# A change to a kernel

A Trainium2 kernel in raw Bass. Each change is traced through the code before it is run; then its result is given, and at the end why.

## The inputs

From the reference program:

~~~python
kernel_name = 'mk_sandwich_d2_jaxref_r8_494bf6'
~~~

The reference program's inputs, by name, type and shape:

~~~text
L0_attn_video: float32 [8, 512, 128]
L0_attn_Wq: float32 [128, 128]
L0_attn_bq: float32 [128]
L0_attn_Wk: float32 [128, 128]
L0_attn_bk: float32 [128]
L0_attn_Wv: float32 [128, 128]
L0_attn_bv: float32 [128]
L0_attn_Wo: float32 [128, 128]
L0_attn_bo: float32 [128]
L0_attn_proj: float32 [32, 8]
L0_attn_W1: float32 [512, 128]
L0_attn_b1: float32 [512]
L0_attn_W2: float32 [128, 512]
L0_attn_b2: float32 [128]
L0_attn_g2: float32 [128]
L0_attn_be2: float32 [128]
L0_attn_g3: float32 [128]
L0_attn_be3: float32 [128]
L0_ffn_in_proj_w: float32 [384, 128]
L0_ffn_in_proj_b: float32 [384]
L0_ffn_out_proj_w: float32 [128, 128]
L0_ffn_out_proj_b: float32 [128]
L0_ffn_gate_w: float32 [8, 128]
L0_ffn_gate_b: float32 [8]
L0_ffn_expert_w: float32 [8, 128, 128]
L0_ffn_expert_b: float32 [8, 128]
L0_ffn_ln1_w: float32 [128]
L0_ffn_ln1_b: float32 [128]
L0_ffn_ln2_w: float32 [128]
L0_ffn_ln2_b: float32 [128]
L1_attn_Wq: float32 [128, 128]
L1_attn_Wk: float32 [128, 128]
L1_attn_Wv: float32 [128, 128]
L1_attn_Wo: float32 [128, 128]
L1_attn_We: float32 [16, 128]
L1_ffn_gate_W: float32 [8, 128]
L1_ffn_w1_e: float32 [8, 128, 512]
L1_ffn_w3_e: float32 [8, 128, 512]
L1_ffn_w2_e: float32 [8, 512, 128]
L1_ffn_w1_s: float32 [8, 128, 64]
L1_ffn_w3_s: float32 [8, 128, 64]
L1_ffn_w2_s: float32 [8, 64, 128]
~~~

## The kernel

This version passes the check below. Parts that the changes do not touch are left out, as marked.

~~~python
from contextlib import ExitStack
import concourse.bass as bass
from concourse import mybir
F32 = mybir.dt.float32
F32R = mybir.dt.float32r
BF16 = mybir.dt.bfloat16
I32, U32 = mybir.dt.int32, mybir.dt.uint32
ALU = mybir.AluOpType
ACT = mybir.ActivationFunctionType
AXX = mybir.AxisListType.X
RMAX = bass.bass_isa.ReduceOp.max
B, S, D = 8, 512, 128
P = 128
T = S // P
H, DH = 16, 8
# ... lines 16 to 23 left out
SCALE = DH ** -0.5
# ... lines 25 to 27 left out
        self.eng, self.sem, self.per, self.passed = eng, sem, per, passed
# ... lines 29 to 31 left out
    def do(self, ins):
        self.n += 1
        return ins.then_inc(self.sem, 1)
    def sync(self, but=0):
        self.eng.wait_ge(self.sem, self.b * self.per + (self.base + self.n - but))
# ... lines 37 to 84 left out
def performer_layer(nc, X, ident, w, consts, padded):
    ctx = ExitStack()
    with ctx:
        sems = []
        def sem(name):
            sems.append(ctx.enter_context(nc.semaphore("pf_" + name)))
            return sems[-1]
# ... lines 92 to 121 left out
        loaded, projected, init, half_ready = sem("loaded"), sem("projected"), sem("init"), sem("half_ready")
# ... lines 123 to 154 left out
        def _(sp):
# ... lines 156 to 159 left out
            sp.wait_ge(init, 1)
            for h in range(H):
                sp.dma_start(feats[h * DH:(h + 1) * DH, h * M:(h + 1) * M], w["projT"]).then_inc(projected, 16)
            for dst, src in loads:
                sp.dma_start(dst[:], src).then_inc(loaded, 16)
# ... lines 165 to 167 left out
        def _(pool):
            nc.gpsimd.memset(feats[:], 0.0).then_inc(init, 1)
            nc.gpsimd.memset(ones[:], 1.0).then_inc(init, 1)
            nc.gpsimd.memset(half[:], -0.5).then_inc(half_ready, 1)
            pool.wait_ge(half_ready, 1)
# ... lines 173 to 175 left out
            def body(i):
                pool.wait_ge(loaded, 16 * len(loads))
# ... lines 178 to 208 left out
        def _(dve):
# ... lines 210 to 231 left out
            def body(i):
# ... lines 233 to 242 left out
                dve.wait_ge(loaded, 16 * len(loads))
# ... lines 244 to 335 left out
            dve.wait_ge(init, 2)
            nc.vector.tensor_scalar_mul(feats[:], feats[:], DH ** -0.25).then_inc(init, 1)
            steps(dve, body)
        @block.scalar
        def _(act):
            act.wait_ge(first_loaded, 16 * len(first_loads))
            def body(i):
# ... lines 343 to 350 left out
                for L in lanes:
                    act.wait_ge(dg_ps[L], i + 1)
                    nc.scalar.activation(dgT[L][:], banks[L][0][0:64, :], ACT.Copy, scale=0.5 * DH ** -0.5).then_inc(dgT_ready[L], 1)
# ... lines 354 to 379 left out
                act.wait_ge(loaded, 16 * len(loads))
# ... lines 381 to 386 left out
        def _(pe):
            pe.wait_ge(first_loaded, 16 * len(first_loads))
            pe.wait_ge(init, 2)
# ... lines 390 to 394 left out
            def body(i):
# ... lines 396 to 410 left out
                pe.wait_ge(init, 3)
# ... lines 412 to 438 left out
                        last.then_inc(qpT_ps[L], 1)
                for L in lanes:
                    pe.wait_ge(kp_ready[L], i + 1)
                    for bank, left in ((banks[L][2], lambda t, g: v[L][:, t, 32 * g:32 * g + 32]), (banks[L][3], lambda t, g: ones[:])):
                        for t in range(T):
                            for g in range(4):
                                last = nc.tensor.matmul(bank[32 * g:32 * g + 32, 0:P], left(t, g),
                                                        kp[L][:, t, g * P:(g + 1) * P], start=t == 0, stop=t == T - 1)
                    last.then_inc(cm_ps[L], 1)
                for L in lanes:
                    pe.wait_ge(qpT_ready[L], i * T + 1)
                    for t in range(T):
                        last = nc.tensor.transpose(tile(banks[L][0], t), qp[L][:, t, 2 * P:3 * P], ident[:])
                    last.then_inc(qpT_ps[L], 1)
                for L in lanes:
                    pe.wait_ge(cm_ready[L], i + 1)
                    for k in range(2):
                        last = nc.tensor.transpose(tile(banks[L][3], k + 1), cm[L][:, k, :], ident[:])
                    last.then_inc(cx_ps[L], 1)
                for L in lanes:
                    pe.wait_ge(qpT_ready[L], i * T + 2)
                    for t in range(T):
                        last = nc.tensor.transpose(tile(banks[L][1], t), qp[L][:, t, 3 * P:4 * P], ident[:])
                    last.then_inc(qpT_ps[L], 1)
                for L in lanes:
                    pe.wait_ge(cx_ready[L], i + 1)
                    pe.wait_ge(qpT_ready[L], i * T + T)
                    for k in range(2):
                        for g in range(4):
                            last = nc.tensor.matmul(banks[L][k][32 * g:32 * g + 32, :], cx[L][:, k, 32 * g:32 * g + 32],
                                                    qpT[L][:, g, :], start=True, stop=True)
                    last.then_inc(nd_ps[L], 1)
                pe.wait_ge(loaded, 16 * len(loads))
                for L in lanes:
                    pe.wait_ge(oT_ready[L], i + 1)
                    for t in range(T):
                        last = nc.tensor.matmul(tile(banks[L][2], t), tile(oT[L], t), wo[:], start=True, stop=True)
                    last.then_inc(wo_ps[L], 1)
                for L in lanes:
                    pe.wait_ge(x1_ready[L], i + 1)
                    transposed(banks[L][3], x1[L], x1T_ps[L])
                for L in lanes:
                    pe.wait_ge(x1T_ready[L], i + 1)
                    for c in range(FC):
                        nc.tensor.matmul(banks[L][c][:], tile(w1, c), x1T[L][:], start=True, stop=True).then_inc(h_ps[L], 1)
                for L in lanes:
                    pe.wait_ge(h_ready[L], i * FC + FC)
                    for t in range(T):
                        for c in range(FC):
                            last = nc.tensor.matmul(tile(banks[L][0], t), hT[L][:, c, t * P:(t + 1) * P], w2[:, c, :],
                                                    start=c == 0, stop=c == FC - 1)
                    last.then_inc(w2_ps[L], 1)
            steps(pe, body)
GH = 4
NG = H // GH
CE = D // 8
HIGH, LOW = (1, 2), (0, 3)
def attention_layer(nc, X, Y, ident, w, consts, causal):
    layer = "rope_" if causal else "ctx_"
# ... lines 498 to 504 stand in the diff
    NL = 2 if causal else 4
    NS = 48 if causal else 96
    STEPS = 2 * H
    if causal:
        STATS, AGGR, EPS_STEP, OFFSETS, NORM = 0, 1, 2, 4, 5
        AT = {"yT": 8, "v": 11, "rT": 14, "q": 16, "k": 18, "o0": 2, "o1": 9, "oT": 12, "wo": 21}
        TURN = 6
    else:
        STATS, AGGR, EPS_STEP, OFFSETS, NORM = 0, 1, 2, 4, 5
        AT = {"yT": 8, "q": 11, "k": 13, "c": 15, "v": 18, "o0": 2, "o1": 10, "oT": 17, "wo": 21}
    MULTIPLY, STATS2 = 1, 23
    AGGR2, EPS2, OFFSETS2, NORM2 = STATS2 + 1, STATS2 + 2, STATS2 + 4, STATS2 + 6
    ctx = ExitStack()
    with ctx:
        sb = lambda name, shape, dt=F32: ctx.enter_context(nc.sbuf_tensor(layer + name, shape, dt))
        sems = []
        def sem(name):
            sems.append(ctx.enter_context(nc.semaphore(layer + name)))
            return sems[-1]
        ps = lambda name, n: ctx.enter_context(nc.psum_tensor(layer + name, [P, n], F32))
        s_bank = [ps(f"s{k}", 512) for k in range(SR)]
        side_bank = [ps(f"side{k}", 512) for k in range(SIDE)]
        st_bank = [ps("st0", 1024), ps("st1", 512 if causal else 1024)]
        o_bank = ps("out", 512)
        if causal:
            width = [S - P * c for c in range(T)]
            place = [(0, 0), (0, 512), (1, 0), (0, 896)]
            units, order = [1024, 256], [[0, 1, 3], [2]]
        else:
            width = [S] * T
            place = [(0, 0), (0, 512), (1, 0), (1, 512)]
            units, order = [1024, 1024], [[0, 1], [2, 3]]
        PW = sum(units)
        at = lambda c: (units[0] if place[c][0] else 0) + place[c][1]
        kst, qst = sb("kst", [KM, NG, GH, S], F32R), sb("qst", [KM, NG, GH, S], F32R)
        probs = [sb(f"probs{k}", [P, GH, PW]) for k in range(2)]
        vaug = [sb(f"vaug{k}", [P, 2, T, GH, 32]) for k in range(2)]
        V = sb("V", [P, B * T, D])
        nm = sb("nm", [P, NG, GH * T])
        cut, cutT = sb("cut", [P, 2, GH * T], F32R), sb("cutT", [P, 32], F32R)
        if causal:
            maskf, maskb, identb = sb("maskf", [P, P]), sb("maskb", [P, P], BF16), sb("identb", [P, P], BF16)
        wq, wk, wv, wo = (sb(n, [P, D]) for n in ("wq", "wk", "wv", "wo"))
        loads = [(wq, w["WqT"]), (wk, w["WkT"]), (wv, w["WvT"])]
        out_loads = [(wo, w["WoT"])]
        yT, qk4 = sb("yT", [P, S]), sb("qk4", [P, 4, S], F32R)
        stats, mv, rstd, nb = sb("stats", [P, T, 6]), sb("mv", [P, B, T, 2]), sb("rstd", [P, B, T]), sb("nb", [P, B, T])
        half = sb("half", [P, T])
        if causal:
            bq, bk, bv = sb("bq", [P, 1]), sb("bk", [P, 1]), sb("bv", [P, D])
            cos, sin = sb("cos", [P, T, D]), sb("sin", [P, T, D])
            bo, gain, shift = sb("bo", [P, D]), sb("gain", [P, D]), sb("shift", [P, D])
            loads += [(bq, w["bq"]), (bk, w["bk"]), (cos, consts["rope_cos"]), (sin, consts["rope_sin"]), (bv, w["bv"])]
            out_loads += [(bo, w["out_proj_b"]), (gain, w["ln1_w"]), (shift, w["ln1_b"])]
            turned, rot, rT, yb = sb("turned", [P, T, D]), sb("rot", [P, T, D]), sb("rT", [P, S]), sb("yb", [P, T, D])
            tokens = lambda c: Y[:, c * T:(c + 1) * T, :]
        else:
            we, c4, y = sb("we", [P, CE]), sb("c4", [CE, 4, S], F32R), sb("y", [P, T, D])
            loads += [(we, w["WeT"])]
            tokens = lambda c: y[:]
# ... lines 565 to 572 stand in the diff
        mh_ready, ml_ready, mT_ready = sem("mh_ready"), sem("ml_ready"), sem("mT_ready")
        m_stored, m_loaded, placed = sem("m_stored"), sem("m_loaded"), sem("placed")
        dve_steps, pool_steps = sem("dve_steps"), sem("pool_steps")
        var_ready, rstd_ready, nb_ready, y_ready, rot_ready = sem("var_ready"), sem("rstd_ready"), sem("nb_ready"), sem("y_ready"), sem("rot_ready")
        yT_ps, yT_ready, rT_ps, rT_ready = sem("yT_ps"), sem("yT_ready"), sem("rT_ps"), sem("rT_ready")
        qk_ps, high_ready, low_ready, stored = sem("qk_ps"), sem("high_ready"), sem("low_ready"), sem("stored")
        v_ps, v_ready, c_ps, c_high, c_low = sem("v_ps"), sem("v_ready"), sem("c_ps"), sem("c_high"), sem("c_low")
        kept, o_ps, o_used, oT_ps, oT_ready = sem("kept"), sem("o_ps"), sem("o_used"), sem("oT_ps"), sem("oT_ready")
        wo_ps, yb_ready, r_ready = sem("wo_ps"), sem("yb_ready"), sem("r_ready")
        var2_ready, rstd2_ready, nb2_ready, z_ready, done = sem("var2_ready"), sem("rstd2_ready"), sem("nb2_ready"), sem("z_ready"), sem("done")
        def group(b, g):
            return b + g // NG, g % NG
        within = lambda b: 0 <= b < B
        tile = lambda ap, t: ap[:, t * P:(t + 1) * P]
        by_token = lambda bank: bank[:].rearrange("p (t d) -> p t d", t=T)
        rounds = range(-2, B + 1)
        ring, side = [], []
        for b in rounds:
            for h in range(STEPS):
                to, tg = group(b, h // 8 + 2)
                if within(to):
                    ring += [("s", to, tg * GH * T + h % 8 * 2 + k) for k in range(2)]
                for name, step in AT.items():
                    own = b - 1 if name in ("o0", "o1", "oT", "wo") else b + 2
                    if step == h and within(own):
                        (side if SIDE else ring).append((name, own, 0))
        spot = {use: n for uses in (ring, side) for n, use in enumerate(uses)}
        assert len(spot) == len(ring) + len(side) == B * (GH * NG * T + len(AT))
        def bank(name, b, k=0):
            return side_bank[0] if SIDE and name != "s" else s_bank[spot[name, b, k] % SR]
        ctx.callback(clear, nc, sems)
        block = ctx.enter_context(nc.Block())
        @block.sync
        def _(sp):
            for dst, src in loads:
                sp.dma_start(dst[:], src).then_inc(loaded, 16)
            if causal:
                sp.dma_start(maskf[:], consts["causal"]).then_inc(masks_loaded, 16)
            for dst, src in out_loads:
                sp.dma_start(dst[:], src).then_inc(out_loaded, 16)
            def copies(dst, rows):
                for k, part in ((0, 0), (2, 1), (4, 2)):
                    sp.dma_start(dst[k:k + 2].rearrange("k p s -> p k s"), rows[:, part:part + 2].bitcast(F32)).then_inc(stored, 16)
            def store_halves(c):
                sp.wait_ge(low_ready, c * 2 + 2)
                copies(halves[c], qk4[:])
                if not causal:
# ... lines 620 to 627 stand in the diff
                    src = contexts[b, 3 * side:3 * side + 3].rearrange("r c t -> (r c) t").unsqueeze(1).broadcast_to([3 * CE, GH, S])
                    sp.dma_start(side_tile[3 * DH:3 * DH + 3 * CE, g].bitcast(F32), src).then_inc(stack[g], 16)
            def store_guard(b, g):
                sp.wait_ge(mT_ready, b * NG + g + 1)
                sp.dma_start(guards[g], cutT[:].bitcast(F32)).then_inc(m_stored, 16)
            def load_guard(b, g):
                sp.wait_ge(m_stored, (b * NG + g + 1) * 16)
                blocks = guards[g].rearrange("(k n) i -> n k i", k=P // 32)
                for part in range(2):
                    src = blocks[part * GH * T:(part + 1) * GH * T].unsqueeze(0)
                    dst = qst[KS + part:KS + part + 1, g].rearrange("o j (t k i) -> o (j t) k i", t=T, i=32)
                    sp.dma_start(dst.bitcast(F32), src).then_inc(m_loaded, 16)
            store_halves(0)
            sp.wait_ge(stored, NS)
            for g in range(3):
                load_stack(0, g, qst, 0)
                load_stack(0, g, kst, 1)
            store_halves(1)
            store_guard(0, 0)
            load_guard(0, 0)
            for b in range(B):
                for g in range(NG):
                    ahead, nxt = group(b, g + 3), group(b, g + 1)
                    if within(ahead[0]):
                        if ahead[1] == 0:
                            sp.wait_ge(stored, (ahead[0] + 1) * NS)
                        if b * NG + g > 0:
                            sp.wait_ge(st_ready, (b * NG + g) * GH * 2)
                        load_stack(*ahead, qst, 0)
                    if within(nxt[0]):
                        if b * NG + g > 0:
                            sp.wait_ge(m_loaded, (b * NG + g) * 32)
                        store_guard(*nxt)
                        load_guard(*nxt)
                    if within(ahead[0]):
                        load_stack(*ahead, kst, 1)
                    if g == 2 and within(b + 2):
                        store_halves(b + 2)
        @block.gpsimd
        def _(pool):
# ... lines 668 to 680 stand in the diff
                nc.gpsimd.tensor_tensor(rstd[:, c], mv[:, c, :, 1], half[:], ALU.pow).then_inc(rstd_ready, 1)
            def inverse_root2(a):
                pool.wait_ge(var2_ready, a + 1)
                nc.gpsimd.tensor_tensor(rstd2[:], mv2[:, :, 1], half[:], ALU.pow).then_inc(rstd2_ready, 1)
            def turn(c, k):
                if c == 0 and k == 0:
                    pool.wait_ge(loaded, 16 * len(loads))
                if k == 0:
                    pool.wait_ge(y_ready, c + 1)
                    pair = lambda ap: ap.rearrange("p t (k two) -> p (t k) two", two=2)
                    for m in range(2):
                        ch.do(nc.gpsimd.tensor_tensor(pair(turned[:])[:, :, m], pair(tokens(c))[:, :, 1 - m], pair(sin[:])[:, :, m], ALU.mult))
                if k == 1:
                    if c:
                        pool.wait_ge(rT_ps, c)
                    ch.do(nc.gpsimd.tensor_tensor(rot[:], tokens(c), cos[:], ALU.mult))
                if k == 2:
                    ch.sync()
                    nc.gpsimd.tensor_tensor(rot[:], rot[:], turned[:], ALU.add).then_inc(rot_ready, 1)
            def with_bias(a):
                if a == 0:
                    pool.wait_ge(out_loaded, 16 * len(out_loads))
                else:
                    pool.wait_ge(r_ready, a)
                nc.gpsimd.tensor_tensor(yb[:], Y[:, a * T:(a + 1) * T, :], bc(bo[:], T), ALU.add).then_inc(yb_ready, 1)
            def finish(a, k):
                if k == 0:
                    pool.wait_ge(z_ready, a + 1)
                if causal:
                    if k == 0:
                        ch.do(nc.gpsimd.tensor_tensor(z[:], z[:], bc(gain[:], T), ALU.mult))
                    else:
                        ch.sync()
                        nc.gpsimd.tensor_tensor(Y[:, a * T:(a + 1) * T, :], z[:], bc(shift[:], T), ALU.add).then_inc(done, 1)
                elif k == 0:
                    x = X[:, a * T:(a + 1) * T, :]
                    nc.gpsimd.tensor_tensor(x, x, z[:], ALU.add).then_inc(done, 1)
            def place_values(b, hf):
                pool.wait_ge(v_ready, b + 1)
                if b:
                    pool.wait_ge(pv_done, ((b - 1) * NG + 2 * hf + 2) * T)
                for s in range(2):
                    h0 = (2 * hf + s) * GH
                    src = V[:, b * T:(b + 1) * T, h0 * DH:(h0 + GH) * DH].rearrange("p t (j d) -> p t j d", d=DH)
                    last = nc.gpsimd.tensor_copy(vaug[hf][:, s, :, :, 9 * s:9 * s + DH], src)
                last.then_inc(placed, 1)
            def hide_future(b, n):
                pool.wait_ge(p_ready, (b * H + n) * 2 + 2)
                row = probs[n // GH % 2][:, n % GH]
                for blocks in (row[:, 0:1024].rearrange("p (two w) -> p two w", two=2)[:, :, 0:P],
                               row[:, 896:896 + 2 * P].rearrange("p (two w) -> p two w", two=2)):
                    last = nc.gpsimd.affine_select(blocks, blocks, [[0, 2], [1, P]], compare_op=ALU.is_ge, fill=0.0,
                                                   base=0, channel_multiplier=-1)
# ... lines 734 to 739 stand in the diff
                    if within(b):
                        if h in (0, 8):
                            place_values(b, h // 8)
                        if causal and h % 2 == 1:
                            hide_future(b, h // 2)
                    if within(c):
                        if h == EPS_STEP and c >= 2:
                            inverse_root(c)
                        if causal and TURN <= h < TURN + 3:
                            turn(c, h - TURN)
                    if within(a):
                        if h == 15 and causal:
                            with_bias(a)
                        if h == EPS2:
                            inverse_root2(a)
                        if h == NORM2:
                            finish(a, 0)
                        if h == NORM2 + 1:
                            finish(a, 1)
        @block.vector
        def _(dve):
            ch = Chain(dve, dve_steps, 0, None)
            ch.start(0)
            if causal:
                dve.wait_ge(masks_loaded, 16)
                nc.vector.tensor_copy(maskb[:], maskf[:])
                nc.vector.tensor_copy(identb[:], ident[:]).then_inc(masks_ready, 1)
            def moments(c, k):
                if k == 0:
                    for t in range(T):
                        last = nc.vector.bn_stats(stats[:, t, :], X[:, c * T + t, :])
                    ch.do(last)
                if k == 1:
                    ch.sync()
                    for t in range(T):
                        last = nc.vector.bn_aggr(mv[:, c, t, :], stats[:, t, :])
                    ch.do(last)
                if k == 2:
                    ch.sync()
                    nc.vector.tensor_scalar_add(mv[:, c, :, 1], mv[:, c, :, 1], EPS).then_inc(var_ready, 1)
            def offsets(c):
                dve.wait_ge(rstd_ready, c + 1)
                nc.vector.scalar_tensor_tensor(nb[:, c], mv[:, c, :, 0], -1.0, rstd[:, c], ALU.mult, ALU.mult).then_inc(nb_ready, 1)
            def low_half(c, k):
                dve.wait_ge(high_ready, c * 2 + k + 1)
                src, high = bank("k" if k else "q", c), qk4[:, HIGH[k]].bitcast(F32)
                if causal:
                    low = nc.vector.scalar_tensor_tensor(qk4[:, LOW[k]], src[:], bk[:] if k else bq[:], high, ALU.add, ALU.subtract)
                else:
                    low = nc.vector.scalar_tensor_tensor(qk4[:, LOW[k]], src[:], 1.0 if k else SCALE, high, ALU.mult, ALU.subtract)
                low.then_inc(low_ready, 1)
            def low_context(c, k):
                dve.wait_ge(c_high, c * 2 + 2)
                nc.vector.scalar_tensor_tensor(c4[:, LOW[k]], bank("c", c)[0:CE, :], 1.0 if k else 0.1, c4[:, HIGH[k]].bitcast(F32),
                                               ALU.mult, ALU.subtract).then_inc(c_low, 1)
            def keep_values(c):
                dve.wait_ge(v_ps, c + 1)
                nc.vector.tensor_tensor(V[:, c * T:(c + 1) * T, :], by_token(bank("v", c)), bc(bv[:], T), ALU.add).then_inc(v_ready, 1)
            def heads(a, hf):
                return bank(f"o{hf}", a)[:].rearrange("p (t j k) -> p t j k", t=T, k=32)
            def sums(a, hf):
                dve.wait_ge(o_ps, a * 2 + hf + 1)
                for s in range(2):
                    last = nc.vector.reciprocal(rc[:, hf, s], heads(a, hf)[:, :, :, 9 * s + DH])
                ch.do(last)
            def weighted(a, hf):
                ch.sync()
                for s in range(2):
                    h0 = (2 * hf + s) * GH
                    dst = o[:, :, h0 * DH:(h0 + GH) * DH].rearrange("p t (j d) -> p t j d", d=DH)
                    last = nc.vector.tensor_tensor(dst, heads(a, hf)[:, :, :, 9 * s:9 * s + DH], each(rc[:, hf, s], DH), ALU.mult)
                last.then_inc(o_used, 1)
            def with_input(a):
                dve.wait_ge(wo_ps, a + 1)
                dve.wait_ge(yb_ready, a + 1)
                if a:
                    dve.wait_ge(z_ready, a)
                nc.vector.tensor_tensor(r[:], by_token(bank("wo", a)), yb[:], ALU.add).then_inc(r_ready, 1)
            def moments2(a, k):
                if k == 0:
                    dve.wait_ge(r_ready, a + 1)
                    for t in range(T):
                        last = nc.vector.bn_stats(stats2[:, t, :], r[:, t, :])
                    ch.do(last)
                if k == 1:
                    ch.sync()
                    for t in range(T):
                        last = nc.vector.bn_aggr(mv2[:, t, :], stats2[:, t, :])
                    ch.do(last)
                if k == 2:
                    ch.sync()
                    nc.vector.tensor_scalar_add(mv2[:, :, 1], mv2[:, :, 1], EPS).then_inc(var2_ready, 1)
            def offsets2(a):
                dve.wait_ge(rstd2_ready, a + 1)
                nc.vector.scalar_tensor_tensor(nb2[:], mv2[:, :, 0], -1.0, rstd2[:], ALU.mult, ALU.mult).then_inc(nb2_ready, 1)
            def largest(b, g, j, t):
                n = (g * GH + j) * T + t
                dve.wait_ge(s_ready, b * 64 + n + 1)
                keys = P * (t + 1) if causal else S
                nc.vector.tensor_reduce(nm[:, g, j * T + t:j * T + t + 1], bank("s", b, n)[:, 0:keys], AXX, ALU.max,
                                        negate=True).then_inc(s_used, 1)
            def cut_guard(b, g, step):
                n = b * NG + g
                if step == 0:
                    dve.wait_ge(s_used, b * 64 + (g + 1) * GH * T)
                    if n:
                        dve.wait_ge(mT_ready, n)
                    nc.vector.tensor_copy(cut[:, 0], nm[:, g]).then_inc(mh_ready, 1)
                if step == 1:
                    dve.wait_ge(mh_ready, n + 1)
                    nc.vector.tensor_tensor(cut[:, 1], nm[:, g], cut[:, 0].bitcast(F32), ALU.subtract).then_inc(ml_ready, 1)
                if step == 2:
                    dve.wait_ge(ml_ready, n + 1)
                    if n:
                        dve.wait_ge(m_stored, n * 16)
                    nc.vector.transpose(cutT[:].bitcast(F32), cut[:].rearrange("p h n -> p (h n)").bitcast(F32)).then_inc(mT_ready, 1)
            for c in range(2):
                for k in range(3):
                    moments(c, k)
# ... lines 859 to 865 stand in the diff
                    g, j, u = h // 8, h // 2 % GH, h % 2
                    ahead, nxt = group(b, g + 2), group(b, g + 1)
                    for t in (2 * u, 2 * u + 1):
                        if within(ahead[0]):
                            largest(*ahead, j, t)
                        if within(nxt[0]) and j == 0:
                            cut_guard(*nxt, t)
                    if within(c):
                        if c >= 2 and STATS <= h < STATS + 3:
                            moments(c, h - STATS)
                        if c >= 2 and h == OFFSETS:
                            offsets(c)
                        if h == AT["q"] + 1:
                            low_half(c, 0)
                        if h == AT["k"] + 1:
                            low_half(c, 1)
                        if not causal and h == AT["c"] + 1:
                            low_context(c, 0)
                            low_context(c, 1)
                        if causal and h == AT["v"]:
                            keep_values(c)
                    if within(a):
                        for hf in range(2):
                            if h == AT[f"o{hf}"]:
                                sums(a, hf)
                            if h == AT[f"o{hf}"] + MULTIPLY:
                                weighted(a, hf)
                        if causal and h == AT["wo"]:
                            with_input(a)
                        if STATS2 <= h < STATS2 + 3:
                            moments2(a, h - STATS2)
                        if h == OFFSETS2:
                            offsets2(a)
        @block.scalar
        def _(act):
            def normalise(c):
                act.wait_ge(nb_ready, c + 1)
                if c and not causal:
                    act.wait_ge(yT_ps, c)
                for t in range(T):
                    last = nc.scalar.activation(tokens(c)[:, t, :], X[:, c * T + t, :], ACT.Identity, scale=rstd[:, c, t:t + 1],
                                                bias=nb[:, c, t:t + 1])
                last.then_inc(y_ready, 1)
            def keep_turned(c):
                act.wait_ge(yT_ps, c + 1)
                nc.scalar.activation(yT[:], bank("yT", c)[:], ACT.Copy).then_inc(yT_ready, 1)
            def keep_rotated(c):
                act.wait_ge(rT_ps, c + 1)
                nc.scalar.activation(rT[:], bank("rT", c)[:], ACT.Copy).then_inc(rT_ready, 1)
            def high_half(c, k):
                act.wait_ge(qk_ps, c * 2 + k + 1)
                if c:
                    act.wait_ge(stored, c * NS)
                src = bank("k" if k else "q", c)
                if causal:
                    high = nc.scalar.activation(qk4[:, HIGH[k]], src[:], ACT.Identity, bias=bk[:] if k else bq[:])
                else:
                    high = nc.scalar.activation(qk4[:, HIGH[k]], src[:], ACT.Identity, scale=1.0 if k else SCALE)
                high.then_inc(high_ready, 1)
            def high_context(c):
# ... lines 926 to 928 left out
                for k, scale in ((0, 0.1), (1, 1.0)):
                    nc.scalar.activation(c4[:, HIGH[k]], bank("c", c)[0:CE, :], ACT.Copy, scale=scale).then_inc(c_high, 1)
# ... lines 931 to 933 left out
            def exponentials(b, n, u):
                if n % GH == 0 and u == 0 and b * NG + n // GH >= 2:
                    act.wait_ge(pv_done, (b * NG + n // GH - 1) * T)
# ... lines 937 to 939 left out
            def keep_out(b, hf):
                act.wait_ge(pv_done, (b * NG + 2 * hf + 2) * T)
# ... lines 942 to 957 left out
            for b in rounds:
                c, a = b + 2, b - 1
                for h in range(STEPS):
                    if within(b):
                        exponentials(b, h // 2, h % 2)
                    if h == 0 and c == 0:
                        act.wait_ge(loaded, 16 * len(loads))
# ... lines 965 to 991 left out
        def _(pe):
            pe.wait_ge(loaded, 16 * len(loads))
            if causal:
                pe.wait_ge(masks_ready, 1)
            def vacated(name, b, k=0):
# ... lines 997 to 1000 left out
                before, b, k = side[n] if alone else ring[n]
# ... lines 1002 to 1023 left out
                    last = nc.tensor.transpose(tile(bank("yT", c), t), tokens(c)[:, t, :], ident[:])
                last.then_inc(yT_ps, 1)
            def turn_rotated(c):
                pe.wait_ge(rot_ready, c + 1)
                vacated("rT", c)
                for t in range(T):
                    last = nc.tensor.transpose(tile(bank("rT", c), t), rot[:, t, :], ident[:])
                last.then_inc(rT_ps, 1)
            def project(c, k):
                if causal:
                    pe.wait_ge(rT_ready, c + 1)
                else:
                    pe.wait_ge(yT_ready, c + 1)
                vacated("k" if k else "q", c)
                nc.tensor.matmul(bank("k" if k else "q", c)[:], (wk if k else wq)[:], (rT if causal else yT)[:], start=True, stop=True
                                 ).then_inc(qk_ps, 1)
            def project_values(c):
                pe.wait_ge(yT_ready, c + 1)
                vacated("v", c)
                for t in range(T):
                    last = nc.tensor.matmul(tile(bank("v", c), t), tile(yT, t), wv[:], start=True, stop=True)
                last.then_inc(v_ps, 1)
            def project_context(c):
                vacated("c", c)
                nc.tensor.matmul(bank("c", c)[0:CE, :], we[:], yT[:], start=True, stop=True).then_inc(c_ps, 1)
            def turn_out(a, hf):
                pe.wait_ge(kept, a * 2 + hf + 1)
                vacated(f"o{hf}", a)
                for t in range(T):
                    last = nc.tensor.transpose(tile(bank(f"o{hf}", a), t), oe[:, hf, t * P:(t + 1) * P], ident[:])
                last.then_inc(o_ps, 1)
            def turn_back(a):
                pe.wait_ge(o_used, a * 2 + 2)
                vacated("oT", a)
                for t in range(T):
                    last = nc.tensor.transpose(tile(bank("oT", a), t), o[:, t, :], ident[:])
                last.then_inc(oT_ps, 1)
            def project_out(a):
                if a == 0:
                    pe.wait_ge(out_loaded, 16 * len(out_loads))
                pe.wait_ge(oT_ready, a + 1)
                vacated("wo", a)
                for t in range(T):
                    last = nc.tensor.matmul(tile(bank("wo", a), t), tile(oT, t), wo[:], start=True, stop=True)
                last.then_inc(wo_ps, 1)
            def score(b, g, j, t):
                n = (g * GH + j) * T + t
                if j == 0 and t == 0:
                    pe.wait_ge(stack[g], (b + 1) * NL * 16)
                vacated("s", b, n)
                keys = P * (t + 1) if causal else S
                out = bank("s", b, n)
                last = nc.tensor.matmul(out[:, 0:keys], qst[0:KS, g, j, t * P:(t + 1) * P], kst[0:KS, g, j, 0:keys],
                                        start=True, stop=not causal)
                if causal:
                    last = nc.tensor.matmul(out[:, keys - P:keys], identb[:], maskb[:], start=False, stop=True)
                last.then_inc(s_ready, 1)
            def scores_by_key(b, g, j, u):
                n = b * H + g * GH + j
                if j == 0 and u == 0:
# ... lines 1084 to 1089 stand in the diff
                                            qst[:, g, j, S - width[c]:S], start=True, stop=True)
                last.then_inc(st_ready, 1)
            def weigh_values(b, g, c):
                if c == 0:
                    if causal:
                        pe.wait_ge(masked, (b * NG + g + 1) * GH)
# ... lines 1096 to 1102 stand in the diff
                s = g % 2
                for j in range(GH):
                    last = nc.tensor.matmul(o_bank[32 * j:32 * j + 32, S - width[c]:S], vaug[g // 2][:, s, c, j, :],
                                            probs[s][:, j, at(c):at(c) + width[c]],
                                            start=s == 0 and c == 0, stop=s == 1 and c == T - 1)
                last.then_inc(pv_done, 1)
            for b in rounds:
                c, a = b + 2, b - 1
                for h in range(STEPS):
                    g, j, u = h // 8, h // 2 % GH, h % 2
                    ahead, behind = group(b, g + 2), group(b, g - 1)
                    if within(ahead[0]):
                        score(*ahead, j, 2 * u)
                    if within(b):
                        scores_by_key(b, g, j, u)
                    if within(ahead[0]):
                        score(*ahead, j, 2 * u + 1)
                    if within(behind[0]) and (j and u == 0 or j == GH - 1):
                        weigh_values(*behind, j - 1 + u)
                    if within(c):
                        if h == AT["yT"]:
                            turn_tokens(c)
                        if causal and h == AT["rT"]:
                            turn_rotated(c)
                        if h == AT["q"]:
                            project(c, 0)
                        if h == AT["k"]:
                            project(c, 1)
                        if not causal and h == AT["c"]:
                            project_context(c)
                        if h == AT["v"]:
                            project_values(c)
                    if within(a):
                        for hf in range(2):
                            if h == AT[f"o{hf}"]:
                                turn_out(a, hf)
                        if h == AT["oT"]:
                            turn_back(a)
                        if h == AT["wo"]:
                            project_out(a)
def shift_logits(nc, ch, lg, red):
    ch.do(nc.vector.tensor_reduce(red[:, :, 0], lg[:], AXX, ALU.max))
    ch.sync()
    return nc.vector.tensor_tensor(lg[:], lg[:], each(red[:, :, 0], NE), ALU.subtract)
def normalise_gates(nc, ch, lg, red):
    ch.do(nc.vector.tensor_reduce(red[:, :, 1], lg[:], AXX, ALU.add))
    ch.sync()
    ch.do(nc.vector.reciprocal(red[:, :, 0], red[:, :, 1]))
    ch.sync()
    ch.do(nc.vector.tensor_tensor(lg[:], lg[:], each(red[:, :, 0], NE), ALU.mult))
    ch.sync()
def choose(nc, ch, k, probs, order, tmp, red, hot):
    left = probs if k == 0 else tmp
    ch.do(nc.vector.tensor_reduce(red[:, :, 0], left[:], AXX, ALU.max))
    ch.sync()
    ch.do(nc.vector.tensor_tensor(hot[:, k], left[:], each(red[:, :, 0], NE), ALU.is_equal))
    ch.sync()
    ch.do(nc.vector.tensor_tensor(hot[:, k], hot[:, k], bc(order[:], probs.shape[1]), ALU.mult))
    ch.sync()
    ch.do(nc.vector.tensor_reduce(red[:, :, 1], hot[:, k], AXX, ALU.max))
# ... lines 1163 to 1173 left out
def gate_tokens(nc, SRC, ident, w, consts, GATES, prefix, experts=None, halves=None, values=None):
    ctx = ExitStack()
    with ctx:
# ... lines 1177 to 1180 left out
        def sem(name):
            sems.append(ctx.enter_context(nc.semaphore(prefix + name)))
            return sems[-1]
# ... lines 1184 to 1203 left out
        loaded, half_ready, passed, dve_steps = sem("loaded"), sem("half_ready"), sem("passed"), sem("dve_steps")
# ... lines 1205 to 1214 left out
        def _(sp):
            for dst, src in loads:
                sp.dma_start(dst[:], src).then_inc(loaded, 16)
# ... lines 1218 to 1225 left out
        def _(pool):
            nc.gpsimd.memset(half[:], -0.5).then_inc(half_ready, 1)
            pool.wait_ge(half_ready, 1)
# ... lines 1229 to 1254 left out
        def _(dve):
            ch = Chain(dve, dve_steps, PER, passed)
            with dve.Fori(0, IT) as i:
# ... lines 1258 to 1278 left out
                dve.wait_ge(loaded, 16 * len(loads))
# ... lines 1280 to 1310 left out
        def _(pe):
            with pe.Fori(0, IT) as i:
# ... lines 1313 to 1317 left out
                pe.wait_ge(loaded, 16 * len(loads))
# ... lines 1319 to 1342 left out
def mixture_layer(nc, X, Y, ident, w, consts):
    ctx = ExitStack()
    with ctx:
# ... lines 1346 to 1349 left out
        def sem(name):
            sems.append(ctx.enter_context(nc.semaphore("mo_" + name)))
            return sems[-1]
# ... lines 1353 to 1364 left out
        loaded, half_ready, passed = sem("loaded"), sem("half_ready"), sem("passed")
# ... lines 1366 to 1372 left out
        def _(sp):
# ... lines 1374 to 1376 left out
            for dst, src in loads:
                sp.dma_start(dst[:], src).then_inc(loaded, 16)
        @block.gpsimd
        def _(pool):
            nc.gpsimd.memset(half[:], -0.5).then_inc(half_ready, 1)
            pool.wait_ge(half_ready, 1)
            with pool.Fori(0, B // LANES) as i:
# ... lines 1384 to 1388 left out
                pool.wait_ge(loaded, 16 * len(loads))
# ... lines 1390 to 1469 left out
def routed_layer(nc, X, ident, w, consts, out, padded):
# ... lines 1471 to 1483 left out
    with ctx:
        sems = []
        def sem(name):
            sems.append(ctx.enter_context(nc.semaphore("sw_" + name)))
            return sems[-1]
# ... lines 1489 to 1496 left out
        upper, before, same, ones = (sb(n, [P, P], BF16) for n in ("upper", "before", "same", "ones"))
# ... lines 1498 to 1517 left out
        first_loaded, tables_loaded, ids_loaded, half_ready = sem("first_loaded"), sem("tables_loaded"), sem("ids_loaded"), sem("half_ready")
        tables_ready, ones_ready, ids_ready = sem("tables_ready"), sem("ones_ready"), sem("ids_ready")
# ... lines 1520 to 1579 left out
        def _(pe):
# ... lines 1581 to 1594 left out
            def ranks(g):
                pe.wait_ge(mask_ready, g + 1)
                if g == 0:
                    pe.wait_ge(tables_ready, 3)
                    pe.wait_ge(ones_ready, 1)
# ... lines 1600 to 1761 left out
        def _(pool):
            nc.gpsimd.memset(half[:], -0.5).then_inc(half_ready, 1)
            nc.gpsimd.memset(ones[:], 1.0).then_inc(ones_ready, 1)
            pool.wait_ge(half_ready, 1)
# ... lines 1766 to 2018 left out
def layouts(i):
# ... lines 2020 to 2036 left out
    order = np.arange(D).reshape(H, DH).T.reshape(-1)
# ... lines 2038 to 2058 left out
    d["hsel"] = (r[:, None] // DH == np.arange(32)[None]).astype(f)
    d["bmask"] = ((r[:, None] % 32) // DH == r[None] // M).astype(f)
# ... lines 2061 to 2063 left out
    same = e[:, None] == e[None]
# ... lines 2065 to 2072 left out
    inv = 1.0 / 10000.0 ** (np.arange(0, DH, 2, dtype=f) / f(DH))
# ... lines 2074 to 2077 left out
    d["rope_sin"] = full(np.stack([-sin, sin], axis=-1).reshape(S, DH))
# ... lines 2079 to 2091 left out
~~~

## The check

Each version is built for the chip and then run in the instruction-level simulator with its race detector on. The run must end, and the outputs must be finite and agree with the reference within bounds. A version can fail by a data race, a semaphore race, a deadlock, NaN or inf, wrong values, a read of memory that it has not written, or a refusal by the build. The simulator fills memory that was never written with NaN and refuses most reads of bytes that still belong to an earlier tile. The race detector takes semaphore waits and drains, with what follows from them, as order. Queue order serves between TensorE's matmuls and transposes, except in the row-tile case below; on another engine it does not order a compute instruction's write after an earlier compute instruction's read, whatever the distance. It also counts as data races, when nothing orders them, two engines on one PSUM bank and 32-partition quadrant, reads included; two matmuls from different row tiles of one tiling mode into one bank and quadrant; and two Pool instructions in which different Q7 cores both read or both write the same 16 partitions, the cores being counted from each operand's start partition. A wait on an engine's compute instruction covers its earlier compute instructions. Most reads of SBUF or PSUM bytes last written under another tensor's name are refused, padding included.

## Change 1, to the kernel above

~~~diff
--- before.py
+++ after.py
@@ -498,7 +498,7 @@
     halves = nc.dram_tensor(layer + "halves", [B, 6, D, S], F32, kind="Internal").ap()
     contexts = None if causal else nc.dram_tensor(layer + "contexts", [B, 6, CE, S], F32, kind="Internal").ap()
     guards = nc.dram_tensor(layer + "guards", [NG, P, 32], F32, kind="Internal").ap()
-    KS = 3 * DH if causal else 3 * (DH + CE)
+    KS = 96
     KM = KS + 2
     SR = 3
     SIDE = 1 if causal else 0
@@ -565,8 +565,8 @@
         oe, rc = sb("oe", [P, 2, S]), sb("rc", [P, 2, 2, T, GH])
         o, oT, r, z = sb("o", [P, T, D]), sb("oT", [P, S]), sb("r", [P, T, D]), sb("z", [P, T, D])
         stats2, mv2, rstd2, nb2 = sb("stats2", [P, T, 6]), sb("mv2", [P, T, 2]), sb("rstd2", [P, T]), sb("nb2", [P, T])
-        loaded, out_loaded, ones_ready, half_ready = sem("loaded"), sem("out_loaded"), sem("ones_ready"), sem("half_ready")
-        init, masks_loaded, masks_ready, masked = sem("init"), sem("masks_loaded"), sem("masks_ready"), sem("masked")
+        loaded, out_loaded, k_clear, half_ready = sem("loaded"), sem("out_loaded"), sem("k_clear"), sem("half_ready")
+        q_clear, init, masks_loaded, masks_ready, masked = sem("q_clear"), sem("init"), sem("masks_loaded"), sem("masks_ready"), sem("masked")
         stack = [sem(f"stack_loaded{g}") for g in range(NG)]
         s_ready, s_used = sem("s_ready"), sem("s_used")
         st_ready, p_ready, pv_done = sem("st_ready"), sem("p_ready"), sem("pv_done")
@@ -620,8 +620,8 @@
                     sp.wait_ge(c_low, c * 2 + 2)
                     copies(contexts[c], c4[:])
             def load_stack(b, g, side_tile, side):
-                if b == 0 and side == 1:
-                    sp.wait_ge(ones_ready, g + 1)
+                if b == 0:
+                    sp.wait_ge(k_clear if side else q_clear, g + 1)
                 src = halves[b, 3 * side:3 * side + 3].rearrange("r (d n) t -> (r d) n t", n=H)[:, g * GH:(g + 1) * GH]
                 sp.dma_start(side_tile[0:3 * DH, g].bitcast(F32), src).then_inc(stack[g], 16)
                 if not causal:
@@ -668,13 +668,6 @@
             ch = Chain(pool, pool_steps, 0, None)
             ch.start(0)
             nc.gpsimd.memset(half[:], -0.5).then_inc(half_ready, 1)
-            for k in range(2):
-                ch.do(nc.gpsimd.memset(vaug[k][:], 0.0))
-            ch.sync()
-            for k in range(2):
-                for s in range(2):
-                    last = nc.gpsimd.memset(vaug[k][:, s, :, :, 9 * s + DH], 1.0)
-            last.then_inc(init, 1)
             pool.wait_ge(half_ready, 1)
             def inverse_root(c):
                 pool.wait_ge(var_ready, c + 1)
@@ -734,6 +727,18 @@
                 last.then_inc(masked, 1)
             inverse_root(0)
             inverse_root(1)
+            for g in range(NG):
+                nc.gpsimd.memset(kst[0:KS, g].bitcast(F32), 0.0).then_inc(k_clear, 1)
+            for k in range(2):
+                ch.do(nc.gpsimd.memset(vaug[k][:], 0.0))
+            ch.sync()
+            for k in range(2):
+                for s in range(2):
+                    ch.do(nc.gpsimd.memset(vaug[k][:, s, :, :, 9 * s + DH], 1.0))
+            ch.sync()
+            pool.wait_ge(k_clear, NG)
+            nc.gpsimd.memset(kst[KS:KM].bitcast(F32), 1.0).then_inc(init, 1)
+            pool.wait_ge(init, 1)
             for b in rounds:
                 c, a = b + 2, b - 1
                 for h in range(STEPS):
@@ -859,7 +864,7 @@
             offsets(0)
             offsets(1)
             for g in range(NG):
-                nc.vector.memset(kst[KS // 32 * 32:KM, g].bitcast(F32), 1.0).then_inc(ones_ready, 1)
+                nc.vector.memset(qst[0:KS, g].bitcast(F32), 0.0).then_inc(q_clear, 1)
             for b in rounds:
                 c, a = b + 2, b - 1
                 for h in range(STEPS):
@@ -1084,6 +1089,8 @@
                     pe.wait_ge(m_loaded, (b * NG + g + 1) * 32)
                 if n:
                     pe.wait_ge(p_ready, n * 2 + u - 1)
+                elif u == 0:
+                    pe.wait_ge(init, 1)
                 for c in order[u]:
                     lo = place[c][1]
                     last = nc.tensor.matmul(st_bank[u][:, lo:lo + width[c]], kst[:, g, j, c * P:(c + 1) * P],
@@ -1096,7 +1103,6 @@
                     else:
                         pe.wait_ge(p_ready, (b * NG + g + 1) * GH * 2)
                     if g % 2 == 0:
-                        pe.wait_ge(init, 1)
                         pe.wait_ge(placed, b * 2 + g // 2 + 1)
                         if b * 2 + g // 2:
                             pe.wait_ge(kept, b * 2 + g // 2)
~~~

### Trace

1. Hunks in order.
   - `KS` becomes 96 in both layers, so `KM` is 98. It was 24/26 (causal) and 72/74 (context). `kst`, `qst` and every slice by `KS` move.
   - Semaphore `ones_ready` is dropped; `k_clear` and `q_clear` are added; `init` stays.
   - `load_stack` waits for `k_clear` or `q_clear` at `g + 1` whenever `b == 0`.
   - The early `vaug` memsets leave the head of Pool's stream.
   - After `inverse_root(1)` Pool gets four `kst[0:KS, g]` zero memsets, the `vaug` memsets, the memset of `kst[KS:KM]` to 1.0 and a wait on `init`.
   - DVE's memset of `kst` to 1.0 becomes a zero memset of `qst[0:KS, g]`.
   - `scores_by_key` waits `init` at `n == 0`, `u == 0`; `weigh_values` loses that wait.

2. Shapes and space. `kst` is `[98, 4, 4, 512]` in 4-byte elements: 4·4·512·4 = 32,768 bytes a partition, as before, since only the partition count grew. Ninety-eight partitions fit in 128. Space does not change.

3. Operands. `kst[0:96, g]` and `qst[0:96, g]` start at partition 0. `kst[96:98]` starts at 96, a quadrant start. All are SBUF, reached by Pool or DVE through `.bitcast(F32)`, the form that the replaced memset used on the same tile. The score matmul contracts 96 rows and the transposed score 98, both starting at row 0; outputs keep their shapes and banks.

4. Does each row of the contraction hold written data? Causal, `b = 0`, `g = 0`: the DMA fills rows 0..23 (`3 * DH`), and the memsets leave 24..95 at zero in both tiles. Context: rows 0..23 and 24..71 come by DMA, 72..95 are zero. Later batches rewrite only the DMA rows, so the zeros persist. Rows 96 and 97 of `qst` come from `load_guard` through `KS + part`, and of `kst` from the 1.0 memset, which covers all `g`, `j` and columns. The extra products are 0·0, so the scores keep their values, and the guard rows still add ones times the cut.

5. Could a stack DMA land before the zero memset beneath it? Trips on SP: `load_stack(0, 0..2, qst, 0)` wait `q_clear` 1, 2, 3; the `kst` calls wait `k_clear` 1, 2, 3. In the loop at `b = 0, g = 0`, `group(0, 3)` is (0, 3), giving waits of 4 and 4. At `g = 1` `ahead` is (1, 0), with no wait, but all four clears were awaited by then. Each semaphore has one engine raising it by 1 four times, in `g` order, so value `g + 1` names memset `g`. `sp.wait_ge(k_clear if side else q_clear, g + 1)` orders the write-after-write pair. The context rows in `[3 * DH:3 * DH + 3 * CE]` follow the same wait.

6. Does PE read the cleared rows in order? `score` waits `stack[g]` for `NL * 16` at `b = 0`, i.e. 32 or 64, the sum of all loads of that `g` on both tiles. SP issued each of those after the clear wait of its own tile, so memset → SP → DMA → PE is a chain of semaphores. The full total means every load has landed.

7. The ones rows formerly reached PE through `ones_ready`, SP and the stack. That path is gone: what stands between Pool's `kst[KS:KM]` write and `kst[:, g, j, ...]`? The first transposed score has `b = 0, g = 0, j = 0, u = 0`, so `n = 0` and the `elif u == 0` branch runs `pe.wait_ge(init, 1)`. For `u = 1`, `n = 0`, PE has already passed that wait. From `n = 1` on, later matmuls sit behind it in PE's queue. Only the `kst[KS:KM]` memset raises `init`, once, so the value is unambiguous. In the meantime `score` reads rows 0:96 only, disjoint from rows 96:98.

8. Removed wait in `weigh_values`: it covered the `vaug` zeros and ones. `weigh_values` for group (0, 0) comes after `scores_by_key(0, 0, 0, 0)`. Pool raises `init` after `ch.sync()` has covered all `vaug` memsets, so PE's earlier wait covers them, and `placed` still covers the copied values.

9. Chain counts on Pool: two zero memsets make `ch.n` 2 and the sync waits 2; four ones memsets make 6 and the next sync waits 6. Later `turn` and `finish` count from 6 in the same Python counter, with base 0. The zero-then-one overlap in `vaug` is closed by the first sync; the four ones memsets touch disjoint columns or tiles.

10. Q7 cores. An operand starting at 96 puts partitions 96 and 97 on core 0 in the checker's count, while full-height operands put them on core 6. The Trainium skill's GPSIMD page says consecutive Pool instructions are no barrier between cores, so is the odd memset fenced on both sides? Before it: the `vaug` memsets write 96..111 on core 6 and `ch.sync()` at 6 waits for them, which also covers the earlier `inverse_root` writes of `rstd` and the `half` memset. The `kst[0:KS]` memsets use cores 0..5 on 0..95, and `pool.wait_ge(k_clear, NG)` covers them besides. After it: `pool.wait_ge(init, 1)` precedes `place_values` and all else in `rounds`. Both sides are fenced.

11. Cycle of waits? DVE runs moments for `c` 0 and 1, which raise `var_ready`; Pool's `inverse_root` raises `rstd_ready`; DVE's `offsets` follow, then the `q_clear` memsets with no wait. Pool's clears need only Pool's own semaphores after `var_ready`. SP has issued the initial weight and mask loads before it waits, and `store_halves(0)` needs PE, ACT, DVE and Pool work that does not need the stacks. PE's `init` wait needs Pool's prefix alone. No loop of dependencies appears.

12. Other accesses: the guard DMA into `qst[96:98]` does not touch the memset rows, so it needs no `q_clear`. Its reuse guards (`m_loaded`, `st_ready`) are untouched. Semaphores rise by one net, made through `sem(...)` and so listed for `clear`.

13. Weighing: the riskiest new access is the Pool memset at start partition 96, whose core mapping differs from its neighbours; `ch.sync()` before it and `pool.wait_ge(init, 1)` after it close it. The ones rows reach PE through `pe.wait_ge(init, 1)`. No fault was found on the printed lines, so the forecast is that this version passes.

Verdict before the run: it passes the check (chance of passing: 91 in 100).

### Result

The version passed the check. It also gave the right result on a Trainium2 chip.

## Why change 1 passed

A near version failed with a data race:

~~~text
RaceCondition: Serialization hazard (Pool instruction with Q7 core 0 writing SBUF partitions 96-111 then Pool instruction with Q7 core 6 writing SBUF partitions 96-111): the earlier instruction is Pool instruction #98 and engine Pool is only synchronized with Pool instructions through #97 when the current instruction issues; two Q7 cores both reading, or both writing, the same 16 SBUF partitions at the same time can corrupt data and hang the Pool engine (seen on trn2 hardware). Make the Pool engine wait for the earlier instruction's completion before it issues the current one.
Earlier instruction:
[cut]
~~~

From that version to this one:

~~~diff
--- before.py
+++ after.py
@@ -739,4 +739,5 @@
             pool.wait_ge(k_clear, NG)
             nc.gpsimd.memset(kst[KS:KM].bitcast(F32), 1.0).then_inc(init, 1)
+            pool.wait_ge(init, 1)
             for b in rounds:
                 c, a = b + 2, b - 1
~~~

The most fragile place is the added memset `nc.gpsimd.memset(kst[KS:KM].bitcast(F32), 1.0).then_inc(init, 1)`. With `KS = 96` it starts at partition 96, so Q7 core 0 writes partitions 96 and 97. A full-height Pool operand starting at 0 has core 6 on partitions 96-111. Pool's program order does not fence the cores from each other, as the Trainium skill's GPSIMD page states for reads of another core's writes. The message adds that two cores writing the same 16 partitions can corrupt data and hang the engine.

On the earlier side, the second `ch.sync()` covers the `vaug` memsets and all Pool work before them. On the later side, `pool.wait_ge(init, 1)` stands before `for b in rounds`.

The near version differs only by lacking that wait. Its message names core 0 then core 6 writing 96-111, with Pool synchronized through #97 and the earlier instruction being #98. Instruction #98 is likely this memset. The later one is likely the first `turned` write in `turn(0, 0)` if the layer is causal, or the first `place_values` copy otherwise; the shown text does not name it. Waits on `loaded`, `y_ready` or `v_ready` at those places do not cover the memset.

The trace in hindsight. Step 10 decided it: it noticed that the start at 96 moves partitions 96 and 97 to core 0 and fenced both sides, with the sync at 6 (two zero memsets plus four ones memsets) and `pool.wait_ge(init, 1)`. The near run shows that the second fence is needed. The result settles for this version the doubts of step 7 (ones rows reach PE through `init`), step 8 (the `vaug` wait moved earlier) and step 11 (no cycle). Step 9's base of 0 rests on `Chain.start`, step 11 partly on ACT's stream, and step 12 on `clear`; those lines are left out, so there only the run confirms them.

To carry over. When a Pool write is moved to a non-zero start partition, recount its Q7 cores from that start, and check for a Pool wait on completion both before it and after it, against full-height Pool neighbours.
